# Start-up ordering of a hand-synchronised layernorm, random-feature and gated-FFN kernel: parameter-load semaphores and reuse of landing slots

A Trainium2 kernel in raw Bass, reviewed for correctness before it was run.

## The reference

~~~python
import numpy as np
import jax
import jax.numpy as jnp
def _softmax(x, axis=-1):
    return jax.nn.softmax(x, axis=axis)
def _gelu(x):
    return jax.nn.gelu(x, approximate=True)
def _silu(x):
    return jax.nn.silu(x)
def _sigmoid(x):
    return jax.nn.sigmoid(x)
def _layernorm(x, axis=-1, eps=1e-05):
    m = jnp.mean(x, axis=axis, keepdims=True)
    v = jnp.var(x, axis=axis, keepdims=True)
    return (x - m) / jnp.sqrt(v + eps)
def _scatter_add(tgt, idx, src, axis=0):
    return tgt.at[idx].add(src)
def _segment_sum(src, seg, n):
    return jax.ops.segment_sum(src, seg, n)
kernel_name = 'mk_recurrent_d1_jaxref_r4_507147'
def setup_inputs(seed: int=0):
    np.random.seed(seed)
    _w = jnp.asarray
    def _L0_attn_setup():
        import jax, jax.numpy as jnp
        import numpy as np
        import math
        NUM_RFS = 256
        DIM = 256
        OUT_DIM = 256
        B, S = (4, 512)
        def _rfs(xw, ab, AB, gs):
            dot_products = jnp.einsum('...d,rd->...r', xw, ab[:, None] * gs)
            correction = (0.5 * jnp.sum(xw * xw, axis=-1))[..., None] * (ab * ab)
            return 1.0 / math.sqrt(NUM_RFS) * AB * jnp.exp(dot_products - correction)
        key = jax.random.key(seed)
        k1, k2, k3, k4 = jax.random.split(key, 4)
        x = jax.random.normal(k1, (B, S, DIM), dtype=jnp.float32) * 0.03
        input_weights = jax.random.normal(k2, (OUT_DIM, DIM), dtype=jnp.float32) * 0.03
        xis = jax.random.uniform(k3, (NUM_RFS,), dtype=jnp.float32) * 0.5
        proj_matrix = jax.random.normal(k4, (NUM_RFS, DIM), dtype=jnp.float32)
        return {'x': x, 'input_weights': input_weights, 'xis': xis, 'proj_matrix': proj_matrix}
    _L0_attn_in = _L0_attn_setup()
    def _L0_ffn_setup():
        import jax, jax.numpy as jnp
        import numpy as np
        D_IN, D_HID = (256, 1024)
        def _ternary(key, shape):
            return jax.random.randint(key, shape, -1, 2).astype(jnp.float32)
        def _tlin(x, w, s):
            return jnp.einsum('bsi,oi->bso', x, w) * s
        key = jax.random.key(seed)
        ks = jax.random.split(key, 12)
        inv = lambda fan: 1.0 / np.sqrt(fan).astype(np.float32)
        return {'x': jax.random.normal(ks[0], (4, 512, D_IN), dtype=jnp.float32), 'w1_w': _ternary(ks[1], (D_HID, D_IN)), 'w1_s': jax.random.uniform(ks[2], (D_HID,), dtype=jnp.float32) * inv(D_IN), 'w2_w': _ternary(ks[3], (D_HID, D_IN)), 'w2_s': jax.random.uniform(ks[4], (D_HID,), dtype=jnp.float32) * inv(D_IN), 'h1_w': _ternary(ks[5], (D_HID, D_HID)), 'h1_s': jax.random.uniform(ks[6], (D_HID,), dtype=jnp.float32) * inv(D_HID), 'h2_w': _ternary(ks[7], (D_HID, D_HID)), 'h2_s': jax.random.uniform(ks[8], (D_HID,), dtype=jnp.float32) * inv(D_HID), 'w3_w': _ternary(ks[9], (D_IN, D_HID)), 'w3_s': jax.random.uniform(ks[10], (D_IN,), dtype=jnp.float32) * inv(D_HID)}
    _L0_ffn_in = _L0_ffn_setup()
    _d = {'L0_attn_x': _L0_attn_in['x'], 'L0_attn_input_weights': _L0_attn_in['input_weights'], 'L0_attn_xis': _L0_attn_in['xis'], 'L0_attn_proj_matrix': _L0_attn_in['proj_matrix'], 'L0_ffn_w1_w': _L0_ffn_in['w1_w'], 'L0_ffn_w1_s': _L0_ffn_in['w1_s'], 'L0_ffn_w2_w': _L0_ffn_in['w2_w'], 'L0_ffn_w2_s': _L0_ffn_in['w2_s'], 'L0_ffn_h1_w': _L0_ffn_in['h1_w'], 'L0_ffn_h1_s': _L0_ffn_in['h1_s'], 'L0_ffn_h2_w': _L0_ffn_in['h2_w'], 'L0_ffn_h2_s': _L0_ffn_in['h2_s'], 'L0_ffn_w3_w': _L0_ffn_in['w3_w'], 'L0_ffn_w3_s': _L0_ffn_in['w3_s']}
    _x0 = _d['L0_attn_x']
    _d['L0_attn_x'] = jax.random.normal(jax.random.fold_in(jax.random.key(seed), 1), (8, 1024, 256), dtype=_x0.dtype)
    del _x0
    return _d
def reference(L0_attn_x, L0_attn_input_weights, L0_attn_xis, L0_attn_proj_matrix, L0_ffn_w1_w, L0_ffn_w1_s, L0_ffn_w2_w, L0_ffn_w2_s, L0_ffn_h1_w, L0_ffn_h1_s, L0_ffn_h2_w, L0_ffn_h2_s, L0_ffn_w3_w, L0_ffn_w3_s):
    def _L0_attn_ref(x, input_weights, xis, proj_matrix):
        import jax, jax.numpy as jnp
        import numpy as np
        import math
        NUM_RFS = 256
        DIM = 256
        OUT_DIM = 256
        B, S = (4, 512)
        def _rfs(xw, ab, AB, gs):
            dot_products = jnp.einsum('...d,rd->...r', xw, ab[:, None] * gs)
            correction = (0.5 * jnp.sum(xw * xw, axis=-1))[..., None] * (ab * ab)
            return 1.0 / math.sqrt(NUM_RFS) * AB * jnp.exp(dot_products - correction)
        ab = xis
        AB = jnp.exp(xis)
        weights = _rfs(input_weights, ab, AB, proj_matrix)
        feats = _rfs(x, ab, AB, proj_matrix)
        return jnp.einsum('bsr,or->bso', feats, weights)
    def _L0_ffn_ref(x, w1_w, w1_s, w2_w, w2_s, h1_w, h1_s, h2_w, h2_s, w3_w, w3_s):
        import jax, jax.numpy as jnp
        import numpy as np
        D_IN, D_HID = (256, 1024)
        def _ternary(key, shape):
            return jax.random.randint(key, shape, -1, 2).astype(jnp.float32)
        def _tlin(x, w, s):
            return jnp.einsum('bsi,oi->bso', x, w) * s
        h = jax.nn.silu(_tlin(x, w1_w, w1_s)) * _tlin(x, w2_w, w2_s)
        h = jax.nn.gelu(_tlin(h, h1_w, h1_s), approximate=False)
        h = jax.nn.gelu(_tlin(h, h2_w, h2_s), approximate=False)
        return _tlin(h, w3_w, w3_s)
    x = L0_attn_x
    xn = _layernorm(x, axis=-1)
    s = _L0_attn_ref(xn, L0_attn_input_weights, L0_attn_xis, L0_attn_proj_matrix)
    g = _silu(_L0_ffn_ref(xn, L0_ffn_w1_w, L0_ffn_w1_s, L0_ffn_w2_w, L0_ffn_w2_s, L0_ffn_h1_w, L0_ffn_h1_s, L0_ffn_h2_w, L0_ffn_h2_s, L0_ffn_w3_w, L0_ffn_w3_s))
    x = x + s * g
    return x
_drawn_inputs = setup_inputs
def setup_inputs(seed=0):
    import zlib
    import numpy as np
    out = dict(_drawn_inputs(seed))
    spreads = {}
    factors = {}
    for name, (base, spread) in spreads.items():
        noise = np.random.default_rng([zlib.crc32(name.encode()), seed]).standard_normal(out[name].shape)
        drawn = base * np.exp(spread * noise) if base else spread * noise
        out[name] = jnp.asarray(drawn.astype(out[name].dtype))
    for name, factor in factors.items():
        out[name] = (out[name] * factor).astype(out[name].dtype)
    return out
~~~

## The kernel before

This version failed with a semaphore race:

~~~text
SemaphoreRace: Activation (I-31986) waits for semaphore $100 s_par >= 16, which can be met by SP (I-53) (incremented it to 16) and also by SP (I-60) (incremented it to 32): on hardware the wait may pass after either.
~~~

~~~python
from contextlib import ExitStack
import concourse.bass as bass
from concourse import mybir
P = 128
D = 256
H = 1024
R = 256
T = 512
NB = T // P
KD = D // P
KH = H // P
RSQRT_SEED = float(0x5F3759DF)
ALU = mybir.AluOpType
ACT = mybir.ActivationFunctionType
F32 = mybir.dt.float32
F32R = mybir.dt.float32r
I32 = mybir.dt.int32
FF, DOT, H1, H2, USES = 0, 8, 10, 18, 26
NSTAGE = 3
PAIRS = [(2, 3), (6, 7), (0, 1)]
BANK_DOT = (6, 7)
BANK_XT = (6, 7)
BANK_Y = (0, 1)
BANK_S = (4, 5)
BANK_Q = 5
BANK_FLAG = 5
BANK_PT = 1
BANK_WT = 0
BANK_QW = 4
BANK_DW = 4
def hidden_bank(m):
    return (m + 2) % 4
def layer_chunks():
    out = [("w1", k) for k in range(KD)] + [("w2", k) for k in range(KD)]
    out += [("h1", k) for k in range(KH)] + [("h2", k) for k in range(KH)]
    out += [("w3", k) for k in range(0, KH, 4)]
    return out
def build(nc, x, win, proj, cols_in, w3s_in, wT, out):
    NT = x.shape[0] // T
    chunks = layer_chunks()
    n_of = {name: sum(c[0] == name for c in chunks) for name in ("w1", "w2", "h1", "h2", "w3")}
    cover = [n_of["w1"] + n_of["w2"], n_of["h1"], n_of["h2"] + n_of["w3"]]
    upto = [cover[0], cover[0] + cover[1], sum(cover)]
    with ExitStack() as ctx:
        def sb(name, shape, dt=F32):
            return ctx.enter_context(nc.sbuf_tensor(name, shape, dt))
        def sem(name):
            return ctx.enter_context(nc.semaphore(name))
        W = {
            "w1": sb("w1", [P, KD, H], F32R), "w2": sb("w2", [P, KD, H], F32R),
            "h1": sb("h1", [P, KH, H], F32R), "h2": sb("h2", [P, KH, H], F32R),
            "w3": sb("w3", [P, KH, D], F32R),
        }
        PT = sb("PT", [P, 2, KD, R], F32R)
        WS = sb("WS", [P, 2, KD, D], F32R)
        with nc.sbuf_tensor("land", [P, KH, 1024], F32) as land:
            pass
        bufB = sb("bufB", [P, KH, 2, T], F32R)
        A = [sb("bufA", [P, KH, 2, T], F32R), bufB]
        xT = sb("xT", [P, KD, 2, T], F32R)
        F = sb("F", [P, KD, 2, T], F32R)
        qrow = sb("qrow", [P, T])
        stage = sb("stage", [P, NSTAGE, T])
        xin = sb("xin", [P, NB, D])
        res = sb("res", [P, NB, D])
        yt = sb("yt", [P, 2, T])
        piece = sb("piece", [P, 2, 256])
        lo = sb("lo", [P, 2, 256], F32R)
        QB = sb("QB", [P, NB, P])
        cols = sb("cols", [P, 34])
        w3s = sb("w3s", [P, D])
        ident = sb("ident", [P, P])
        ones = sb("ones", [P, 1])
        ck = sb("ck", [P, 32])
        ckr = sb("ckr", [P, 3])
        flags = sb("flags", [1, 3], I32)
        st = sb("st", [P, NB, 6])
        mv = sb("mv", [P, NB, 2])
        sm = sb("sm", [P, 4, NB])
        ss = sb("ss", [P, NB])
        ssw = sb("ssw", [P, KD])
        ab2 = sb("ab2", [P, KD])
        amp = sb("amp", [P, 3, KD])
        ps = ctx.enter_context(nc.psum_tensor("ps", [P, 8, T], F32))
        s_par = sem("s_par")
        s_pj = sem("s_pj")
        s_wi = sem("s_wi")
        s_x = sem("s_x")
        s_res = sem("s_res")
        s_out = sem("s_out")
        g_cst = sem("g_cst")
        p_pw = sem("p_pw")
        p_qw = sem("p_qw")
        p_fl = sem("p_fl")
        p_dw = sem("p_dw")
        p_xT = sem("p_xT")
        p_q = sem("p_q")
        p_st = sem("p_st")
        p_y = sem("p_y")
        p_s = sem("p_s")
        a_ck = sem("a_ck")
        a_ab = sem("a_ab")
        a_pj = sem("a_pj")
        a_sqw = sem("a_sqw")
        a_sq = sem("a_sq")
        a_ew = sem("a_ew")
        a_st = sem("a_st")
        a_y = sem("a_y")
        v_c = sem("v_c")
        v_ck = sem("v_ck")
        v_qw = sem("v_qw")
        v_pt = sem("v_pt")
        v_dw = sem("v_dw")
        v_wt = sem("v_wt")
        v_ckr = sem("v_ckr")
        v_fl = sem("v_fl")
        v_xn = sem("v_xn")
        v_qb = sem("v_qb")
        v_qr = sem("v_qr")
        v_xT = sem("v_xT")
        v_b = sem("v_b")
        v_e = sem("v_e")
        v_st = sem("v_st")
        v_y = sem("v_y")
        v_o = sem("v_o")
        lay = ("ff", "h1", "h2", "w3")
        g_raw = {n: [sem(f"g_raw_{n}{i}") for i in range(2)] for n in lay}
        g_lo = {n: sem("g_lo_" + n) for n in lay}
        p_us = {n: sem("p_us_" + n) for n in lay}
        def scale_col(layer, m):
            return cols[:, 8 * layer + m:8 * layer + m + 1]
        xis = cols[:, 32:34]
        def buf(t, layer):
            return A[(3 * t + layer) % 2]
        NS = KH + 2
        flat = [v[:, :, :].rearrange("p a b -> p (a b)") for v in (res, yt)]
        slots = [land[:, k, :] for k in range(KH)] + flat
        s_ck = [sem(f"s_ck{i}") for i in range(NS)]
        slot_of = [0, 1, 2, 3, 4, 5, 6, 7, 0, 1, 2, 3, 4, 5, 6, 7, 8, 9, 4, 5, 6, 7]
        assert len(slot_of) == len(chunks)
        def landed(i):
            return s_ck[slot_of[i]], 16 * slot_of[:i + 1].count(slot_of[i])
        def in_slot_before(i):
            return max((j for j in range(i) if slot_of[j] == slot_of[i]), default=None)
        pj = slots[8].rearrange("p (a b) -> p a b", a=4)[:, 0:2, :]
        wi = slots[9].rearrange("p (a b) -> p a b", a=4)[:, 0:2, :]
        QBw = slots[9][:, 2 * D:3 * D].rearrange("p (a b) -> p a b", a=2)
        qw = slots[9][:, 3 * D:4 * D]
        WF = wi
        w_kpm = {n: w.rearrange("(k p) m -> p k m", p=P) for n, w in wT.items()}
        x_t = x.rearrange("(t p b) d -> t p b d", p=P, b=NB)
        o_t = out.rearrange("(t p b) d -> t p b d", p=P, b=NB)
        block = ctx.enter_context(nc.Block())
        def chunk_dst(i):
            name, k = chunks[i]
            if name == "w3":
                return W[name][:, k:k + 4, :].rearrange("p a b -> p (a b)")
            return W[name][:, k, :]
        @block.sync
        def _(sp):
            sp.dma_start(xin[:, :, :], x_t[0]).then_inc(s_x, 16)
            sp.dma_start(cols[:, :], cols_in).then_inc(s_par, 16)
            sp.dma_start(pj[:, :, :], proj.rearrange("(a p) d -> p a d", p=P)).then_inc(s_pj, 16)
            sp.dma_start(wi[:, :, :], win.rearrange("(a p) d -> p a d", p=P)).then_inc(s_wi, 16)
            def load_x(t):
                sp.wait_ge(p_xT, t)
                sp.wait_ge(a_sq, NB * t)
                sp.dma_start(xin[:, :, :], x_t[t]).then_inc(s_x, 16)
            for i, (name, k) in enumerate(chunks):
                if slot_of[i] == 8:
                    sp.wait_ge(p_pw, 2)
                    sp.wait_ge(a_sqw, 2)
                    sp.wait_ge(v_dw, 2)
                if in_slot_before(i) is not None:
                    sp.wait_ge(v_ck, in_slot_before(i) + 1)
                n = 4 if name == "w3" else 1
                sp.dma_start(slots[slot_of[i]].rearrange("p (a b) -> p a b", a=n),
                             w_kpm[name][:, k:k + n, :]).then_inc(landed(i)[0], 16)
                if i + 1 == upto[0]:
                    sp.dma_start(w3s[:, :], w3s_in).then_inc(s_par, 16)
                if i + 1 == upto[1] and NT > 1:
                    load_x(1)
            sp.wait_ge(v_ck, len(chunks))
            def store(t):
                for j in range(2):
                    sp.wait_ge(v_o, 2 * t + j + 1)
                    sp.dma_start(o_t[t][:, 2 * j:2 * j + 2, :], res[:, 2 * j:2 * j + 2, :]).then_inc(s_out, 16)
            for t in range(NT):
                if t:
                    store(t - 1)
                    sp.wait_ge(s_out, 32 * t)
                sp.dma_start(res[:, :, :], x_t[t]).then_inc(s_res, 16)
                if t + 2 < NT:
                    load_x(t + 2)
            store(NT - 1)
            sp.wait_ge(s_out, 32 * NT)
        @block.gpsimd
        def _(pool):
            pool.memset(ident[:, :], 0.0).then_inc(g_cst, 1)
            pool.memset(ones[:, :], 1.0).then_inc(g_cst, 1)
            pool.wait_ge(g_cst, 2)
            pool.affine_select(out=ident[:, :], in_=ident[:, :], compare_op=ALU.not_equal, fill=1.0,
                               base=0, pattern=[[-1, P]], channel_multiplier=1).then_inc(g_cst, 1)
            def stream(name, t, pieces):
                n0 = t * len(pieces)
                def fetch(c):
                    if n0 + c >= 2:
                        pool.wait_ge(g_lo[name], n0 + c - 1)
                    src = pieces[c][0]
                    slot = piece[:, c % 2, :].rearrange("p (a b) -> p a b", a=src.shape[1])
                    pool.dma_start(slot, src).then_inc(g_raw[name][c % 2], 16)
                fetch(0)
                for c, (_, rounded) in enumerate(pieces):
                    if c + 1 < len(pieces):
                        fetch(c + 1)
                    pool.wait_ge(g_raw[name][c % 2], 16 * ((n0 + c) // 2 + 1))
                    if n0 + c >= 2:
                        pool.wait_ge(p_us[name], n0 + c - 1)
                    a = rounded.shape[1]
                    slot = piece[:, c % 2, :].rearrange("p (a b) -> p a b", a=a)
                    dst = lo[:, c % 2, :].rearrange("p (a b) -> p a b", a=a)
                    pool.tensor_tensor(dst, slot, rounded.bitcast(F32), ALU.subtract).then_inc(g_lo[name], 1)
            def pieces_of(name, m):
                blk = slice(m * P, (m + 1) * P)
                return [(w_kpm[name][:, k:k + 2, blk], W[name][:, k:k + 2, blk])
                        for k in range(0, w_kpm[name].shape[1], 2)]
            pieces = {n: [q for m in range(KH) for q in pieces_of(n, m)] for n in ("h1", "h2")}
            pieces["ff"] = [q for m in range(KH) for n in ("w1", "w2") for q in pieces_of(n, m)]
            pieces["w3"] = [(w_kpm["w3"][:, k:k + 1, :], W["w3"][:, k:k + 1, :])
                            for b in range(NB) for k in range(KH)]
            def load_flag(n):
                pool.wait_ge(v_fl, n + 1)
                return pool.value_load(flags[0:1, n:n + 1])
            rounds = {}
            for t in range(NT + 1):
                if t == 0:
                    rounds[0] = load_flag(0)
                if t < NT:
                    with pool.If(rounds[0] > 0):
                        if t:
                            pool.wait_ge(p_st, USES * t)
                        stream("ff", t, pieces["ff"])
                if t:
                    with pool.If(rounds[2] > 0):
                        pool.wait_ge(p_st, USES * t + (DOT if t < NT else 0))
                        stream("w3", t - 1, pieces["w3"])
                if t == NT:
                    break
                if t == 0:
                    rounds[1] = load_flag(1)
                with pool.If(rounds[1] > 0):
                    pool.wait_ge(p_st, USES * t + H1)
                    stream("h1", t, pieces["h1"])
                if t == 0:
                    rounds[2] = load_flag(2)
                with pool.If(rounds[2] > 0):
                    pool.wait_ge(p_st, USES * t + H2)
                    stream("h2", t, pieces["h2"])
        @block.tensor
        def _(pe):
            def transposes(dst, src, blk):
                for b in range(src.shape[1]):
                    last = pe.transpose(dst[:, b * P:(b + 1) * P], src[:, b, blk * P:(blk + 1) * P], ident[:, :])
                return last
            def load_flag(n):
                pe.wait_ge(v_fl, n + 1)
                return pe.value_load(flags[0:1, n:n + 1])
            def flag_sum(n):
                pe.wait_ge(v_ckr, n + 1)
                pe.matmul(ps[0:1, BANK_FLAG, n:n + 1], ckr[:, n:n + 1], ones[:, :],
                          start=True, stop=True).then_inc(p_fl, 1)
            def dot(dst, r, src, n):
                return group(dst, [(PT[:, wh, kd, r * P:(r + 1) * P], src[:, kd, xh, 0:n])
                                   for kd in range(KD) for wh in range(2) for xh in range(2)])
            def turn_x(t):
                pe.wait_ge(v_xn, t + 1)
                if t:
                    pe.wait_ge(a_st, USES * (t - 1) + DOT + 2)
                for kd in range(KD):
                    last = transposes(ps[:, BANK_XT[kd], :], xin, kd)
                last.then_inc(p_xT, 1)
                pe.wait_ge(v_qb, t + 1)
                if t:
                    pe.wait_ge(v_o, 2 * (t - 1))
                    pe.wait_ge(v_fl, 3)
                transposes(ps[:, BANK_Q, :], QB, 0).then_inc(p_q, 1)
            def group(dst, terms, more=()):
                for n, (stat, mov) in enumerate(terms[:-1]):
                    pe.matmul(dst, stat, mov, start=(n == 0), stop=False)
                for name, c, piece_terms in more:
                    pe.wait_ge(g_lo[name], c + 1)
                    for stat, mov in piece_terms:
                        mm = pe.matmul(dst, stat, mov, start=False, stop=False)
                    mm.then_inc(p_us[name], 1)
                return pe.matmul(dst, *terms[-1], start=False, stop=True)
            def gated(t, general):
                for m in range(KH):
                    i = USES * t + FF + m
                    if m == 0 and t:
                        pe.wait_ge(a_st, USES * (t - 1) + H2 + 6)
                    elif m == 2:
                        if t:
                            pe.wait_ge(a_st, USES * t)
                        else:
                            pe.wait_ge(v_pt, 2)
                    elif m >= 3:
                        pe.wait_ge(v_b, KH * t + m - 2)
                    blk = slice(m * P, (m + 1) * P)
                    for n, name in enumerate(("w1", "w2")):
                        c = 2 * m + n
                        terms = [(W[name][:, k, blk], xT[:, k, xh, :]) for k in range(KD) for xh in range(2)]
                        more = [("ff", 2 * KH * t + c, [(lo[:, c % 2, k * P:(k + 1) * P], xT[:, k, xh, :])
                                                         for k in range(KD) for xh in range(2)])] if general else []
                        last = group(ps[:, PAIRS[m % 3][n], :], terms, more)
                    last.then_inc(p_st, 1)
            def hidden(t, layer, general):
                name, base = (("h1", H1), ("h2", H2))[layer]
                act = buf(t, layer)
                for m in range(KH):
                    i = USES * t + base + m
                    if m >= 4 or layer == 1:
                        pe.wait_ge(a_st, i - 3)
                    elif m == 0:
                        pe.wait_ge(v_b, KH * t + 7)
                    elif m >= 2 and t:
                        pe.wait_ge(v_y, 2 * (t - 1) + m - 1)
                    blk = slice(m * P, (m + 1) * P)
                    terms = [(W[name][:, k, blk], act[:, k, h, :]) for k in range(KH) for h in range(2)]
                    more = []
                    if general:
                        for kc in range(KH // 2):
                            more.append((name, 4 * KH * t + 4 * m + kc,
                                         [(lo[:, kc % 2, q * P:(q + 1) * P], act[:, 2 * kc + q, h, :])
                                          for q in range(2) for h in range(2)]))
                    if m == 0:
                        before = USES * t + (FF if layer == 0 else H1)
                        pe.wait_ge(v_st, before + KH)
                    group(ps[:, hidden_bank(m), :], terms, more).then_inc(p_st, 1)
            def down(t, general):
                act = buf(t, 2)
                for b in range(NB):
                    if b == 0:
                        pe.wait_ge(v_st, USES * (t + 1))
                        if t + 1 < NT:
                            pe.wait_ge(v_b, KH * (t + 1) + 6)
                    tok = slice(b * P, (b + 1) * P)
                    terms = [(act[:, k, h, tok], W["w3"][:, k, :]) for k in range(KH) for h in range(2)]
                    more = [("w3", NB * KH * t + KH * b + k, [(act[:, k, h, tok], lo[:, k % 2, :]) for h in range(2)])
                            for k in range(KH)] if general else []
                    last = group(ps[:, BANK_Y[b // 2], (b % 2) * D:(b % 2 + 1) * D], terms, more)
                    if b % 2:
                        last.then_inc(p_y, 1)
            def mix(t):
                for b in range(NB):
                    if b == 0:
                        pe.wait_ge(v_st, USES * t + DOT + 2)
                        if t == 0:
                            pe.wait_ge(v_wt, 2)
                        else:
                            pe.wait_ge(v_o, 2 * t)
                    if b == 2 and t + 1 < NT:
                        pe.wait_ge(v_qr, t + 2)
                    tok = slice(b * P, (b + 1) * P)
                    terms = [(F[:, r, h, tok], WS[:, g, r, :]) for r in range(KD) for h in range(2) for g in range(2)]
                    last = group(ps[:, BANK_S[b // 2], (b % 2) * D:(b % 2 + 1) * D], terms)
                    if b % 2:
                        last.then_inc(p_s, 1)
            def either(flag, layer):
                with pe.If(flag > 0):
                    layer(True)
                with pe.Else():
                    layer(False)
            pe.wait_ge(g_cst, 3)
            pe.wait_ge(a_pj, 2)
            for kd in range(KD):
                last = transposes(ps[:, BANK_PT, kd * R:(kd + 1) * R], pj, kd)
            last.then_inc(p_pw, 1)
            pe.wait_ge(s_wi, 16)
            for kd in range(KD):
                last = transposes(ps[:, BANK_WT, kd * D:(kd + 1) * D], wi, kd)
            last.then_inc(p_pw, 1)
            pe.wait_ge(v_qw, 1)
            transposes(ps[:, BANK_QW, 0:D], QBw, 0).then_inc(p_qw, 1)
            turn_x(0)
            rounds = {}
            for t in range(NT + 1):
                if t < NT:
                    pe.wait_ge(v_xT, 2 * (t + 1))
                    if t == 0:
                        pe.wait_ge(v_qr, 1)
                        flag_sum(0)
                        rounds[0] = load_flag(0)
                    either(rounds[0], lambda general: gated(t, general))
                if t:
                    either(rounds[2], lambda general: down(t - 1, general))
                if t == NT:
                    break
                if t == 0:
                    for r in range(KD):
                        dot(ps[:, BANK_DW, r * D:(r + 1) * D], r, F, D).then_inc(p_dw, 1)
                pe.wait_ge(v_b, KH * (t + 1))
                for r in range(KD):
                    dot(ps[:, BANK_DOT[r], :], r, xT, T).then_inc(p_st, 1)
                if t == 0:
                    flag_sum(1)
                    rounds[1] = load_flag(1)
                either(rounds[1], lambda general: hidden(t, 0, general))
                if t == 0:
                    flag_sum(2)
                if t + 1 < NT:
                    turn_x(t + 1)
                mix(t)
                if t == 0:
                    rounds[2] = load_flag(2)
                either(rounds[2], lambda general: hidden(t, 1, general))
        TAKE = {"start": [cover[0]], FF: [1] * KH, H1: [2, 2, 2, 1, 1, 1, 1, 0]}
        assert sum(TAKE[FF]) == cover[1] and sum(TAKE[H1]) == cover[2]
        @block.scalar
        def _(act):
            at = iter(range(len(chunks)))
            def take(n):
                for i in [next(at) for _ in range(n)]:
                    act.wait_ge(*landed(i))
                    act.activation(chunk_dst(i), slots[slot_of[i]], ACT.Identity).then_inc(a_ck, 1)
            def to_stage(i, bank, func, scale=1.0):
                act.wait_ge(p_st, i + 1)
                if i >= NSTAGE:
                    act.wait_ge(v_st, i - NSTAGE + 1)
                act.activation(stage[:, i % NSTAGE, :], ps[:, bank, :], func, scale=scale).then_inc(a_st, 1)
            def squares(dst, src, signal, before):
                if before:
                    act.wait_ge(signal, before)
                act.activation(ps[:, BANK_Q, 0:D], src, ACT.Square, accum_out=dst).then_inc(signal, 1)
            def norms(t):
                act.wait_ge(v_xn, t + 1)
                if t:
                    act.wait_ge(v_qb, t)
                    act.wait_ge(v_o, 2 * (t - 1))
                for b in range(NB):
                    squares(ss[:, b:b + 1], xin[:, b, :], a_sq, NB * t + b)
            act.wait_ge(s_par, 16)
            act.activation(amp[:, 0, :], xis, ACT.Exp).then_inc(a_ab, 1)
            act.wait_ge(s_pj, 16)
            for a in range(KD):
                act.activation(pj[:, a, :], pj[:, a, :], ACT.Copy, scale=xis[:, a:a + 1]).then_inc(a_pj, 1)
            act.wait_ge(s_wi, 16)
            for a in range(KD):
                squares(ssw[:, a:a + 1], wi[:, a, :], a_sqw, a)
            norms(0)
            take(TAKE["start"][0])
            for t in range(NT + 1):
                if t < NT:
                    for m in range(KH):
                        if t == 0:
                            take(TAKE[FF][m])
                        to_stage(USES * t + FF + m, PAIRS[m % 3][0], ACT.Silu, scale_col(0, m))
                if t:
                    for j in range(2):
                        act.wait_ge(v_y, 2 * (t - 1) + j + 1)
                        act.activation(yt[:, j, :], yt[:, j, :], ACT.Silu).then_inc(a_y, 1)
                if t == NT:
                    break
                if t == 0:
                    for r in range(KD):
                        act.wait_ge(v_dw, r + 1)
                        act.activation(WF[:, r, :], WF[:, r, :], ACT.Exp).then_inc(a_ew, 1)
                for r in range(KD):
                    i = USES * t + DOT + r
                    act.wait_ge(v_e, KD * t + r + 1)
                    full = stage[:, i % NSTAGE, :]
                    act.activation(full, full, ACT.Exp).then_inc(a_st, 1)
                for layer, base in ((0, H1), (1, H2)):
                    for m in range(KH):
                        if t == 0 and layer == 0:
                            take(TAKE[H1][m])
                        to_stage(USES * t + base + m, hidden_bank(m), ACT.Gelu, scale_col(2 + layer, m))
                        if layer == 0 and m == 5 and t + 1 < NT:
                            norms(t + 1)
        @block.vector
        def _(dve):
            chained = [0]
            def link(ins):
                chained[0] += 1
                ins.then_inc(v_c, 1)
                dve.wait_ge(v_c, chained[0])
            at = iter(range(len(chunks)))
            def take(n):
                for i in [next(at) for _ in range(n)]:
                    dve.wait_ge(a_ck, i + 1)
                    slot = slots[slot_of[i]]
                    dve.scalar_tensor_tensor(out=slot, in0=slot, scalar=1.0,
                                             in1=chunk_dst(i).bitcast(F32), op0=ALU.mult, op1=ALU.not_equal,
                                             accum_out=ck[:, i:i + 1]).then_inc(v_ck, 1)
                    if i + 1 in upto:
                        n = upto.index(i + 1)
                        dve.wait_ge(v_ck, i + 1)
                        dve.reduce_sum(ckr[:, n:n + 1], ck[:, upto[n] - cover[n]:upto[n]],
                                       mybir.AxisListType.X).then_inc(v_ckr, 1)
                        waiting.append(n)
            waiting = []
            def give_flag():
                n = waiting.pop()
                dve.wait_ge(p_fl, n + 1)
                dve.tensor_copy(flags[0:1, n:n + 1], ps[0:1, BANK_FLAG, n:n + 1]).then_inc(v_fl, 1)
            def split(hi, rest, full):
                link(dve.tensor_copy(hi, full))
                return dve.tensor_tensor(rest, full, hi.bitcast(F32), ALU.subtract)
            def norm_cols(dst, sums):
                for b in range(dst.shape[1]):
                    last = dve.tensor_scalar(dst[:, b, :], sums[:, b:b + 1].to_broadcast([P, P]), -0.5, None, ALU.mult)
                return last
            def exponent(out, prods, r, norm):
                return dve.scalar_tensor_tensor(out=out, in0=norm, scalar=ab2[:, r:r + 1], in1=prods,
                                                op0=ALU.mult, op1=ALU.add)
            def stats(t, b):
                if b == 0:
                    dve.wait_ge(s_x, 16 * (t + 1))
                link(dve.bn_stats(st[:, b, :], xin[:, b, :]))
                return dve.bn_aggr(mv[:, b, :], st[:, b, :])
            def rstd():
                var, y, u = sm[:, 0, :], sm[:, 1, :], sm[:, 2, :]
                link(dve.tensor_scalar(var, mv[:, :, 1], 1e-5, None, ALU.add))
                link(dve.tensor_scalar(y.bitcast(I32), var.bitcast(I32), 1, None, ALU.logical_shift_right))
                link(dve.tensor_scalar(y.bitcast(I32), y.bitcast(I32), -1.0, RSQRT_SEED, ALU.mult, ALU.add))
                for _ in range(3):
                    link(dve.scalar_tensor_tensor(out=u, in0=y, scalar=-0.5, in1=y, op0=ALU.mult, op1=ALU.mult))
                    link(dve.tensor_tensor(u, u, var, ALU.mult))
                    link(dve.scalar_tensor_tensor(out=y, in0=u, scalar=1.5, in1=y, op0=ALU.add, op1=ALU.mult))
            def normalise(t, b):
                return dve.tensor_scalar(xin[:, b, :], xin[:, b, :], mv[:, b, 0:1], sm[:, 1, b:b + 1],
                                         ALU.subtract, ALU.mult)
            def part(t, n):
                if n < 4:
                    last = stats(t, n)
                    if n == 3:
                        link(last)
                elif n == 4:
                    rstd()
                    for b in range(NB):
                        last = normalise(t, b)
                    last.then_inc(v_xn, 1)
                elif n == 6:
                    dve.wait_ge(a_sq, NB * (t + 1))
                    if t:
                        dve.wait_ge(p_q, t)
                    norm_cols(QB, ss).then_inc(v_qb, 1)
            def turned(t):
                dve.wait_ge(p_xT, t + 1)
                for kd in range(KD):
                    split(xT[:, kd, 0, :], xT[:, kd, 1, :], ps[:, BANK_XT[kd], :]).then_inc(v_xT, 1)
                    if kd == 0 and t:
                        norm_row(t)
            def norm_row(t):
                dve.wait_ge(p_q, t + 1)
                dve.tensor_copy(qrow[:, :], ps[:, BANK_Q, :]).then_inc(v_qr, 1)
            def final(t):
                dve.wait_ge(s_res, 16 * (t + 1))
                for j in range(2):
                    dve.wait_ge(a_y, 2 * t + j + 1)
                    dve.wait_ge(p_s, 2 * t + j + 1)
                    link(dve.tensor_tensor(yt[:, j, :], yt[:, j, :], ps[:, BANK_S[j], :], ALU.mult))
                    o = res[:, 2 * j:2 * j + 2, :].rearrange("p a b -> p (a b)")
                    dve.tensor_tensor(o, o, yt[:, j, :], ALU.add).then_inc(v_o, 1)
            for n in range(5):
                part(0, n)
            dve.wait_ge(a_sqw, 2)
            norm_cols(QBw, ssw).then_inc(v_qw, 1)
            part(0, 6)
            turned(0)
            norm_row(0)
            take(TAKE["start"][0])
            dve.wait_ge(p_pw, 2)
            split(F[:, :, 0, 0:D], F[:, :, 1, 0:D],
                  ps[:, BANK_WT, :].rearrange("p (a b) -> p a b", a=KD)).then_inc(v_pt, 1)
            split(PT[:, 0, :, :], PT[:, 1, :, :],
                  ps[:, BANK_PT, :].rearrange("p (a b) -> p a b", a=KD)).then_inc(v_pt, 1)
            give_flag()
            dve.wait_ge(p_qw, 1)
            dve.wait_ge(s_par, 16)
            dve.tensor_tensor(ab2[:, :], xis, xis, ALU.mult)
            link(dve.tensor_copy(qw, ps[:, BANK_QW, 0:D]))
            for t in range(NT + 1):
                if t < NT:
                    for m in range(KH):
                        i = USES * t + FF + m
                        if t == 0:
                            take(TAKE[FF][m])
                        full = stage[:, i % NSTAGE, :]
                        dve.wait_ge(a_st, i + 1)
                        dve.scalar_tensor_tensor(out=full, in0=ps[:, PAIRS[m % 3][1], :], scalar=scale_col(1, m),
                                                 in1=full, op0=ALU.mult, op1=ALU.mult).then_inc(v_b, 1)
                        dve.wait_ge(v_b, KH * t + m + 1)
                        h = buf(t, 0)
                        split(h[:, m, 0, :], h[:, m, 1, :], full).then_inc(v_st, 1)
                if t:
                    for j in range(2):
                        dve.wait_ge(p_y, 2 * (t - 1) + j + 1)
                        for b in range(2):
                            half = slice(b * D, (b + 1) * D)
                            last = dve.tensor_tensor(yt[:, j, half], ps[:, BANK_Y[j], half], w3s[:, :], ALU.mult)
                        last.then_inc(v_y, 1)
                if t == NT:
                    final(t - 1)
                    break
                if t == 0:
                    for r in range(KD):
                        dve.wait_ge(p_dw, r + 1)
                        exponent(WF[:, r, :], ps[:, BANK_DW, r * D:(r + 1) * D], r, qw).then_inc(v_dw, 1)
                    dve.wait_ge(a_ab, 1)
                    link(dve.tensor_scalar(amp[:, 1, :], amp[:, 0, :], 1.0 / 16.0, None, ALU.mult))
                    link(dve.tensor_tensor(amp[:, 2, :], amp[:, 1, :], amp[:, 1, :], ALU.mult))
                for r in range(KD):
                    i = USES * t + DOT + r
                    dve.wait_ge(p_st, i + 1)
                    dve.wait_ge(v_st, i - NSTAGE + 1)
                    exponent(stage[:, i % NSTAGE, :], ps[:, BANK_DOT[r], :], r, qrow[:, :]).then_inc(v_e, 1)
                if t:
                    final(t - 1)
                if t == 0:
                    for r in range(KD):
                        dve.wait_ge(a_ew, r + 1)
                        w = WF[:, r, :]
                        link(dve.tensor_scalar(w, w, amp[:, 2, r:r + 1], None, ALU.mult))
                        split(WS[:, 0, r, :], WS[:, 1, r, :], w).then_inc(v_wt, 1)
                for r in range(KD):
                    i = USES * t + DOT + r
                    dve.wait_ge(a_st, i + 1)
                    split(F[:, r, 0, :], F[:, r, 1, :], stage[:, i % NSTAGE, :]).then_inc(v_st, 1)
                if t == 0:
                    give_flag()
                for layer, base in ((0, H1), (1, H2)):
                    for m in range(KH):
                        i = USES * t + base + m
                        if t == 0 and layer == 0:
                            take(TAKE[H1][m])
                            dve.wait_ge(v_ck, cover[0] + cover[1] + sum(TAKE[H1][:m + 1]))
                        dve.wait_ge(a_st, i + 1)
                        h = buf(t, 1 + layer)
                        split(h[:, m, 0, :], h[:, m, 1, :], stage[:, i % NSTAGE, :]).then_inc(v_st, 1)
                        if layer == 0 and m < 7 and t + 1 < NT:
                            part(t + 1, m)
                    if layer == 0:
                        if t == 0:
                            give_flag()
                        if t + 1 < NT:
                            turned(t + 1)
def kernel(**inputs):
    import numpy as np
    import concourse.bacc as bacc
    from concourse.bass_utils import run_bass_kernel_spmd as run
    a = {k.removeprefix("L0_"): np.asarray(v) for k, v in inputs.items()}
    x = a["attn_x"]
    def by_partition(v):
        return v.reshape(-1, P).T
    arrays = {
        "in_x": x.reshape(-1, D),
        "in_win": a["attn_input_weights"],
        "in_proj": a["attn_proj_matrix"],
        "in_cols": np.concatenate([by_partition(a[n]) for n in
                                   ("ffn_w1_s", "ffn_w2_s", "ffn_h1_s", "ffn_h2_s", "attn_xis")], axis=1),
        "in_w3s": np.broadcast_to(a["ffn_w3_s"], (P, D)),
    }
    for n in ("w1", "w2", "h1", "h2", "w3"):
        arrays["in_" + n] = a[f"ffn_{n}_w"].T
    arrays = {k: np.ascontiguousarray(v) for k, v in arrays.items()}
    nc = bacc.Bacc("TRN2", target_bir_lowering=False, num_devices=1)
    t = {k: nc.dram_tensor(k, v.shape, mybir.dt.from_np(v.dtype), kind="ExternalInput").ap()
         for k, v in arrays.items()}
    out = nc.dram_tensor("out_0", arrays["in_x"].shape, F32, kind="ExternalOutput").ap()
    build(nc, t["in_x"], t["in_win"], t["in_proj"], t["in_cols"], t["in_w3s"],
          {n: t["in_" + n] for n in ("w1", "w2", "h1", "h2", "w3")}, out)
    r = run(nc, [arrays], core_ids=[0])
    return r.results[0]["out_0"].reshape(x.shape)
~~~

## The change

The kernel stages weights through ten landing slots, two of which are the memory of `res` and `yt`. Those two first hold the projection matrix, the input weights and their feature scratch. This version gives the `w3s` load its own semaphore, so that `s_par` counts only the `cols` load, and makes VectorE wait for `w3s` before its first use. It also holds the load into slot 8, and slot 9 behind it, until the random-feature weights have been scaled and split into `WS`.

~~~diff
--- before.py
+++ after.py
@@ -83,8 +83,9 @@
         amp = sb("amp", [P, 3, KD])
         ps = ctx.enter_context(nc.psum_tensor("ps", [P, 8, T], F32))
         s_par = sem("s_par")
         s_pj = sem("s_pj")
+        s_w3s = sem("s_w3s")
         s_wi = sem("s_wi")
         s_x = sem("s_x")
         s_res = sem("s_res")
         s_out = sem("s_out")
@@ -169,16 +170,16 @@
             for i, (name, k) in enumerate(chunks):
                 if slot_of[i] == 8:
                     sp.wait_ge(p_pw, 2)
                     sp.wait_ge(a_sqw, 2)
-                    sp.wait_ge(v_dw, 2)
+                    sp.wait_ge(v_wt, 2)
                 if in_slot_before(i) is not None:
                     sp.wait_ge(v_ck, in_slot_before(i) + 1)
                 n = 4 if name == "w3" else 1
                 sp.dma_start(slots[slot_of[i]].rearrange("p (a b) -> p a b", a=n),
                              w_kpm[name][:, k:k + n, :]).then_inc(landed(i)[0], 16)
                 if i + 1 == upto[0]:
-                    sp.dma_start(w3s[:, :], w3s_in).then_inc(s_par, 16)
+                    sp.dma_start(w3s[:, :], w3s_in).then_inc(s_w3s, 16)
                 if i + 1 == upto[1] and NT > 1:
                     load_x(1)
             sp.wait_ge(v_ck, len(chunks))
             def store(t):
@@ -592,8 +593,9 @@
                         dve.wait_ge(v_b, KH * t + m + 1)
                         h = buf(t, 0)
                         split(h[:, m, 0, :], h[:, m, 1, :], full).then_inc(v_st, 1)
                 if t:
+                    dve.wait_ge(s_w3s, 16)
                     for j in range(2):
                         dve.wait_ge(p_y, 2 * (t - 1) + j + 1)
                         for b in range(2):
                             half = slice(b * D, (b + 1) * D)
~~~

## The check

The check is the build for the chip, then a run in the instruction-level simulator with its race detector on. The run must end, and the outputs must be finite and agree with the reference within bounds. The ways it can end:

A. it passes
B. a data race: two accesses to the same memory (SBUF, PSUM or DRAM) that nothing orders, a PSUM bank conflict among them
C. a semaphore race: a wait that different increments can meet, or an increment or clear that is not ordered with a wait and can change what the wait sees
D. deadlock or hang: instructions wait on each other for ever, whether the build finds the cycle, the simulator stops, or the run times out
E. NaN or inf turns up in an output or on the way
F. wrong values: finite, but they differ from the reference by more than the check allows
G. a read of memory that was never written or still holds another tile's data, or an access out of bounds
H. the build refuses the kernel: no space, an operand or instruction that the hardware rules do not allow, or a check of the builder such as low-precision accumulation
I. the chip stops the program with an error

## The review, before the run

**Parameter semaphores.** `s_par` now gets one increment, from `cols`. Both of its waits ask for 16, so no second DMA can meet them. `s_w3s` also gets one increment, and VectorE waits for it before the only reader of `w3s`. The reported race is closed.

**Other DMA semaphores.**
- `s_x`: the second load waits for `p_xT`, which follows `v_xn`, which follows VectorE's own `s_x` wait.
- `s_ck[4]` reaches 16, 32 and 48 for chunks 4, 12 and 18. Each reload waits for `v_ck` of the previous occupant, which follows ScalarE's wait.
- `s_res` is separated by `v_o`. `s_out` is awaited at the full 32 per trip.

**Slots 8 and 9.** `wi` and `WF` share the first half of `yt`; `QBw` and `qw` fill the rest.
- The last readers of `WF` are the two operations of `split(WS[:, 0, r, :], WS[:, 1, r, :], w)`, and the second increments `v_wt`.
- `v_wt >= 2` therefore follows the `Exp` in place, the scaling, and every use of `qw`.
- `QBw` is covered by `p_qw` through VectorE. `pj` and the transposes of `wi` are covered by `p_pw`.
- Chunk 17 has no wait of its own, but it follows chunk 16 on SP.

**Deadlock from the later wait.** `v_wt` needs gated(0), the DW dots, the two token dots, and no chunk past 11. Chunks 12–15 need `v_ck` 5 to 8, which the FF takes supply. Chunks 16 and 17 are first taken at H1 m=2, after `v_wt`. There is no cycle.

**`land` over `bufB`.** H1 step m at t=0 writes slot m. Slots 4–7 are last taken at steps 3–6, one step earlier, and VectorE waits for `v_ck`. `res` is loaded only after `v_ck >= 22`.

**Stage ring and activations.** `p_st`, `a_st` and `v_st` each advance 8+2+8+8 = 26 per trip. The wait `i - NSTAGE + 1` frees exactly the tile used three steps before. `buf(t,0)` reuses `buf(t-1,1)` only after PE has finished hidden(t-1,1).

**Bank 5.** Squares, the Q transpose, flags and the second half of mix share it.
- norms(1) precedes the ScalarE copy of chunk 21. That copy leads through `a_ck`, `v_ck` and `v_ckr` to flag_sum(2), so the junk squares do not overwrite the flag.
- The next Q transpose waits for `v_fl` 3. mix waits for `v_qr` before b=2.

**Doubtful: bank 4.** The two DW dots both go to `ps[:, BANK_DW, r * D:(r + 1) * D]`, each with its own `p_dw` increment.
- VectorE may read columns 0–255 at `p_dw >= 1`, and nothing orders that read against PE's write of columns 256–511.
- The bytes differ but the bank is the same. The Trainium skill's page "PSUM — Partial Sum Buffer" calls concurrent use of one bank and quadrant by two engines a collision.
- In time they should not meet. PE runs gated m=7 once `v_b` is 5, then issues 16 short matmuls. VectorE still has several gated steps, each with a 1024-column compare.
- A detector that judges banks by ordering alone would object. This place deserves the least trust.

**Doubtful: ScalarE scratch.** The second `wi` square and the first norms(0) square write the same bank-5 scratch. `before` is 0 there, so no wait separates them. They are same-engine writes in program order and nobody reads the scratch.

**Numerics.** Ternary weights are exact in float32r, so all flags are 0 and the correction branches stay idle. Activations, projection and features use hi plus lo. Three Newton steps settle the reciprocal root. The factor `(AB/16)^2` is applied once, on the weight side, and matches the reference. Token layout `(t p b)` agrees between load, transpose and store.

**Space.** SBUF use is about 204 KiB per partition and is unchanged by the edit.

Chances: A 0.52, B 0.34, C 0.03, D 0.04, E 0.01, F 0.03, G 0.02, H 0.01, I 0.00.

Forecast: A

## The result

The version failed with a data race.

~~~text
RaceCondition: Single-core race (core 0)
WRITE(ps) without proper synchronization with prior op WRITE(ps) which is Activation instruction #5, but this WRITE is only synchronized with Activation instructions through #4.
Prior Instruction I-31993 : ACT Activation wait:S[a_sqw]>=1 out=[dt.float32@ps_set+2560:[[4096, 128], [1, 256]], dt.float32@ssw_set+1:[[2, 128], [1, 1]]] in=[dt.float32@yt_set+256:[[1024, 128], [1, 256]], 0, 1, 0] func=ActivationFunctionType.Square  update:S[a_sqw]++1
Current Instruction I-31995 : ACT Activation wait:S[v_xn]>=1 out=[dt.float32@ps_set+2560:[[4096, 128], [1, 256]], dt.float32@ss_set:[[4, 128], [1, 1]]] in=[dt.float32@xin_set:[[1024, 128], [1, 256]], 0, 1, 0] func=ActivationFunctionType.Square  update:S[a_sq]++1
~~~

## The repair

A later version passed the same check. Against the failing version:

~~~diff
--- before.py
+++ after.py
@@ -23,7 +23,7 @@
 BANK_Y = (0, 1)
 BANK_S = (4, 5)
 BANK_Q = 5
-BANK_FLAG = 5
+BANK_FLAG = 4
 BANK_PT = 1
 BANK_WT = 0
 BANK_QW = 4
@@ -268,7 +268,9 @@
                 return pe.value_load(flags[0:1, n:n + 1])
             def flag_sum(n):
                 pe.wait_ge(v_ckr, n + 1)
-                pe.matmul(ps[0:1, BANK_FLAG, n:n + 1], ckr[:, n:n + 1], ones[:, :],
+                if n:
+                    pe.wait_ge(v_dw, 2)
+                pe.matmul(ps[0:1, BANK_FLAG, D + n:D + n + 1], ckr[:, n:n + 1], ones[:, :],
                           start=True, stop=True).then_inc(p_fl, 1)
             def dot(dst, r, src, n):
                 return group(dst, [(PT[:, wh, kd, r * P:(r + 1) * P], src[:, kd, xh, 0:n])
@@ -283,7 +285,6 @@
                 pe.wait_ge(v_qb, t + 1)
                 if t:
                     pe.wait_ge(v_o, 2 * (t - 1))
-                    pe.wait_ge(v_fl, 3)
                 transposes(ps[:, BANK_Q, :], QB, 0).then_inc(p_q, 1)
             def group(dst, terms, more=()):
                 for n, (stat, mov) in enumerate(terms[:-1]):
@@ -356,6 +357,7 @@
                     if b == 0:
                         pe.wait_ge(v_st, USES * t + DOT + 2)
                         if t == 0:
+                            pe.wait_ge(v_fl, 3)
                             pe.wait_ge(v_wt, 2)
                         else:
                             pe.wait_ge(v_o, 2 * t)
@@ -428,17 +430,17 @@
                 if i >= NSTAGE:
                     act.wait_ge(v_st, i - NSTAGE + 1)
                 act.activation(stage[:, i % NSTAGE, :], ps[:, bank, :], func, scale=scale).then_inc(a_st, 1)
-            def squares(dst, src, signal, before):
+            def squares(dst, src, scratch, signal, before):
                 if before:
                     act.wait_ge(signal, before)
-                act.activation(ps[:, BANK_Q, 0:D], src, ACT.Square, accum_out=dst).then_inc(signal, 1)
+                act.activation(ps[:, BANK_Q, scratch:scratch + D], src, ACT.Square, accum_out=dst).then_inc(signal, 1)
             def norms(t):
                 act.wait_ge(v_xn, t + 1)
                 if t:
                     act.wait_ge(v_qb, t)
                     act.wait_ge(v_o, 2 * (t - 1))
                 for b in range(NB):
-                    squares(ss[:, b:b + 1], xin[:, b, :], a_sq, NB * t + b)
+                    squares(ss[:, b:b + 1], xin[:, b, :], 0, a_sq, NB * t + b)
             act.wait_ge(s_par, 16)
             act.activation(amp[:, 0, :], xis, ACT.Exp).then_inc(a_ab, 1)
             act.wait_ge(s_pj, 16)
@@ -446,7 +448,7 @@
                 act.activation(pj[:, a, :], pj[:, a, :], ACT.Copy, scale=xis[:, a:a + 1]).then_inc(a_pj, 1)
             act.wait_ge(s_wi, 16)
             for a in range(KD):
-                squares(ssw[:, a:a + 1], wi[:, a, :], a_sqw, a)
+                squares(ssw[:, a:a + 1], wi[:, a, :], D, a_sqw, a)
             norms(0)
             take(TAKE["start"][0])
             for t in range(NT + 1):
@@ -502,7 +504,7 @@
             def give_flag():
                 n = waiting.pop()
                 dve.wait_ge(p_fl, n + 1)
-                dve.tensor_copy(flags[0:1, n:n + 1], ps[0:1, BANK_FLAG, n:n + 1]).then_inc(v_fl, 1)
+                dve.tensor_copy(flags[0:1, n:n + 1], ps[0:1, BANK_FLAG, D + n:D + n + 1]).then_inc(v_fl, 1)
             def split(hi, rest, full):
                 link(dve.tensor_copy(hi, full))
                 return dve.tensor_tensor(rest, full, hi.bitcast(F32), ALU.subtract)
@@ -605,8 +607,8 @@
                     final(t - 1)
                     break
                 if t == 0:
+                    dve.wait_ge(p_dw, 2)
                     for r in range(KD):
-                        dve.wait_ge(p_dw, r + 1)
                         exponent(WF[:, r, :], ps[:, BANK_DW, r * D:(r + 1) * D], r, qw).then_inc(v_dw, 1)
                     dve.wait_ge(a_ab, 1)
                     link(dve.tensor_scalar(amp[:, 1, :], amp[:, 0, :], 1.0 / 16.0, None, ALU.mult))
~~~

## Which parts matter

Each of these was run through the same check:

- the repair without its part at lines 26 to 26 (from `BANK_FLAG = 5`) of the failing version: failed with a data race ("PsumBankConflict: PSUM bank conflict (core 0): DVE READ(ps) and the earlier PE WRITE(ps) both use PSUM bank 5, partitions 0-31, and nothing orders them: the earlier instruction is PE instruction #261 and engine DVE is only synchronized with PE instructions through #249. Two engines may not access one 2048-byte PSUM bank within the same 32-partition quadrant at the same time, reads included and whether or not their bytes overlap (here partitions 0-127 on PE and 0-0 on DVE): the bank is one single-ported RAM per partition and the hardware does not arbitrat")
- the repair without its part at lines 271 to 286 (from `pe.matmul(ps[0:1, BANK_FLAG, n:n + 1], ckr[:, n:n + 1], ones[:, :],`) of the failing version: read memory that it had not written, or went out of bounds ("RuntimeError: Attempt to read data for psum tensor ps (id: 1) accessed memory that's uninitialized")
- the repair without its part at lines 359 to 359 (from `pe.wait_ge(v_wt, 2)`) of the failing version: failed with a data race ("PsumBankConflict: PSUM bank conflict (core 0): DVE READ(ps) and the earlier PE WRITE(ps) both use PSUM bank 4, partitions 0-31, and nothing orders them: the earlier instruction is PE instruction #277 and engine DVE is only synchronized with PE instructions through #249. Two engines may not access one 2048-byte PSUM bank within the same 32-partition quadrant at the same time, reads included and whether or not their bytes overlap (here partitions 0-127 on PE and 0-0 on DVE): the bank is one single-ported RAM per partition and the hardware does not arbitrat")
- the repair without its part at lines 505 to 609 (from `dve.tensor_copy(flags[0:1, n:n + 1], ps[0:1, BANK_FLAG, n:n + 1]).then`) of the failing version: failed with a data race ("PsumBankConflict: PSUM bank conflict (core 0): DVE READ(ps) and the earlier PE WRITE(ps) both use PSUM bank 4, partitions 0-31, and nothing orders them: the earlier instruction is PE instruction #103 and engine DVE is only synchronized with PE instructions through #95. Two engines may not access one 2048-byte PSUM bank within the same 32-partition quadrant at the same time, reads included and whether or not their bytes overlap (here partitions 0-127 on PE and 0-127 on DVE): the bank is one single-ported RAM per partition and the hardware does not arbitra")
- only the part of the repair at lines 26 to 26 (from `BANK_FLAG = 5`) of the failing version: failed with a data race, as before
- only the part of the repair at lines 271 to 286 (from `pe.matmul(ps[0:1, BANK_FLAG, n:n + 1], ckr[:, n:n + 1], ones[:, :],`) of the failing version: failed with a data race, as before

## Why

**The fault.** `squares` writes its unwanted elementwise result to one fixed place:

`act.activation(ps[:, BANK_Q, 0:D], src, ACT.Square, accum_out=dst).then_inc(signal, 1)`

It orders two consecutive calls only through `if before:` and `act.wait_ge(signal, before)`. At start-up there are two families of calls, with two signals. The loop over `wi` uses `a_sqw` with `before` 0 and 1. `norms(0)` then uses `a_sq` and begins again with `before = NB * t + b = 0`.

**Counting ScalarE's instructions.** #1 is the `Exp`, #2 and #3 are the copies of `pj`, and #4 and #5 are the two `wi` squares. #5 waits for `a_sqw >= 1`, so ScalarE has observed #4 complete. The next instruction is the first square of `norms(0)`, whose only wait is `v_xn >= 1`.

That wait does not lead back to #5. VectorE gives `v_xn` in `part(0, 4)` and executes `dve.wait_ge(a_sqw, 2)` only afterwards. Two writes of `ps` bank 5, columns 0 to 255, therefore stand with nothing between them. The message says exactly this: synchronised "through #4", with #5 as the prior write. Both output offsets, 2560, are bank 5 column 0.

**An inherited fault.** The edit did not touch these lines. The previous version was stopped by the race at the wait on `s_par`, which stands earlier in ScalarE's program. With `s_w3s` separate, this fault was the one reported.

**What removes it.** The repair gives `squares` a `scratch` argument: the `wi` squares go to columns `D` to `2*D`, and `norms` stays at column 0. The two writes no longer share a byte, so the overlap is gone rather than hidden. Both are on one engine, so sharing the bank is no conflict.

This part was not removed or run alone. The inference rests on the message and on the four runs that keep it: none reports this pair, and each fails elsewhere. The two runs of a single other part failed as before.

**A second conflict.** `dve.wait_ge(p_dw, r + 1)` lets VectorE read bank 4 after the first DW dot while PE may still write the second. Counting PE instructions non-general: 23 up to `flag_sum(0)`, 64 in `gated(0)`, then 8 per dot. That gives #95 and #103, the very numbers in the run that left out lines 505 to 609. Changing the wait to `p_dw >= 2` before the loop cures it. The same wait is in the failing version, where the run ended before reporting it.

**The flag move.** Line 26, the new column `D + n`, the `v_dw` wait in `flag_sum`, the deleted `v_fl` wait in `turn_x` and the new one in `mix` belong together. The runs that leave out pieces break that set:
- With bank 5 kept and the `turn_x` wait gone, #261 is the last `QB` transpose of `turn_x(1)`, and #249 is `flag_sum(2)`.
- With the old matmul column, the reader takes bank 4 columns that had not been written.
- Without the `mix` wait, #277 ends the first half of `mix(0)`.

The failing version already had `pe.wait_ge(v_fl, 3)` before that `QB` transpose. These runs therefore show that pieces of the set need each other, not that the move was needed. The `v_dw` wait was not left out by itself.

**Not settled.** Whether the `scratch` change plus `p_dw >= 2`, with the flags left in bank 5, would pass is not run. Adding `act.wait_ge(a_sqw, 2)` before `norms(0)` instead of separate columns is also not run.

## On a chip

The reported pair should do no harm on a chip: both writes come from ScalarE, whose queue the skill's PSUM page calls strict FIFO, the sums go to separate `ssw` and `ss`, and by the code nobody reads those scratch values. The bank-4 read during the second DW dot is different: by the same page, a TensorE write and a VectorE read that meet in one bank and quadrant raise an error and can return wrong data. Whether the two would meet in time is not shown.

## The review in hindsight

The review found the exact pair and dismissed it. It wrote that "`before` is 0 there, so no wait separates them" and then closed the matter with "They are same-engine writes in program order and nobody reads the scratch." It assumed that program order on one engine counts as ordering for the race detector.

The code argues against that. `squares` makes each call with a nonzero `before` wait for the previous one on the same engine, `link` does so on VectorE, and `pool.wait_ge(g_cst, 2)` does so on GpSimd. The skill's page "VectorE: DVE Perf Modes" also says that a same-engine read-after-write can need a semaphore. That a value is never read did not matter to this detector, which reported a write against a write.

The bank-4 doubt was also real, as the run without lines 505 to 609 shows. It was played down with "In time they should not meet", although the review noted that a detector judging by ordering would object. Either doubt, judged by ordering alone, gives B. The forecast was A, with B at 0.34.

## What to carry to other kernels

When a helper chains its calls through a semaphore passed as an argument, look at the places where the semaphore changes: the first call of the new chain may have no wait on the last call of the old one, even on the same engine. Scratch output that ScalarE writes and nobody reads still needs an ordered or separate destination under this check. For PSUM, judge a bank by waits and not by likely timing or by columns: a read by one engine and a write by another in the same bank and quadrant must be ordered one way or the other, whatever their columns. After repairing one start-up race, look again at everything that follows it, since each run here reported a single fault.
